# A change to a kernel

A Trainium2 kernel in raw Bass. Each change is traced through the code before it is run; then its result is given, and at the end why.

## The inputs

The reference program's inputs, by name, type and shape:

~~~text
x: float32 [16, 256, 256]
ctx_1024: float32 [16, 256, 256]
mask_BxSxS2_fk0: float32 [16, 256, 256]
L0_xattn_Wq: float32 [256, 256]
L0_xattn_bq: float32 [256]
L0_xattn_Wk: float32 [256, 256]
L0_xattn_bk: float32 [256]
L0_xattn_Wv: float32 [256, 256]
L0_xattn_bv: float32 [256]
L0_xattn_Wo: float32 [256, 256]
L0_xattn_bo: float32 [256]
L0_xattn_Wg: float32 [256, 256]
L0_xattn_bg: float32 [256]
L0_xattn_W1: float32 [1024, 256]
L0_xattn_b1: float32 [1024]
L0_xattn_W2: float32 [256, 1024]
L0_xattn_b2: float32 [256]
L0_xattn_g1: float32 [256]
L0_xattn_be1: float32 [256]
L0_xattn_g2: float32 [256]
L0_xattn_be2: float32 [256]
L1_xattn_ln1_s: float32 [256]
L1_xattn_ln1_b: float32 [256]
L1_xattn_sa_wq: float32 [256, 256]
L1_xattn_sa_wk: float32 [256, 256]
L1_xattn_sa_wv: float32 [256, 256]
L1_xattn_sa_wo: float32 [256, 256]
L1_xattn_ln2_s: float32 [256]
L1_xattn_ln2_b: float32 [256]
L1_xattn_ca_wq: float32 [256, 256]
L1_xattn_ca_wk: float32 [256, 256]
L1_xattn_ca_wv: float32 [256, 256]
L1_xattn_ca_wo: float32 [256, 256]
L1_xattn_ln3_s: float32 [256]
L1_xattn_ln3_b: float32 [256]
L1_xattn_mlp_w1: float32 [256, 1024]
L1_xattn_mlp_b1: float32 [1024]
L1_xattn_mlp_w2: float32 [1024, 256]
L1_xattn_mlp_b2: float32 [256]
~~~

## The kernel

This version passes the check below. Parts that the changes do not touch are left out, as marked.

~~~python
from contextlib import ExitStack
import concourse.bass as bass
from concourse import mybir
F32 = mybir.dt.float32
F32R = mybir.dt.float32r
BF16 = mybir.dt.bfloat16
ALU = mybir.AluOpType
ACT = mybir.ActivationFunctionType
AX_X = mybir.AxisListType.X
P = 128
B, S, D = 16, 256, 256
H, HD = 16, 16
FF = 1024
KC = D // P
TT = S // P
FT = FF // P
CH = 4
BLK = 32
NPASS = 3
MLP = (0, 2)
KEYED = (1, 2)
ALL = (0, 1, 2)
# ... lines 23 to 25 left out
NBLK = len(Q_PARTS)
ROWS = NBLK * HD
NSPLIT = 3
TOP = CH * NSPLIT
VW = HD + 1
HEAD = tuple(8 * (c // 2) + 2 * j + c % 2 for c in range(CH) for j in range(CH))
# ... lines 32 to 34 left out
WQ, WK, WV, WO, WG = range(5)
C_LN, C_LN2, C_BQ, C_BK, C_B1, NCOL = 0, 12, 20, 22, 24, 40
R_BV, R_BO, R_BG, R_B2, NROW = 0, 1, 2, 3, 5
UNITS = (("a", 0, (WQ, WK, WV)), ("a", 0, (WO, WG)), ("w1", 0, ()), ("w2", 0, ()),
# ... lines 39 to 53 stand in the diff
    def __init__(self, p, c, i=None):
        self.p, self.c, self.i, self.par = p, c, i, c % 2
        self.b = c if i is None else i * 2 + c
        self.first = i is None and c == 0
# ... lines 58 to 64 left out
        self.nxt2, self.nxt, self.cur = at(2), at(1), at(0)
        self.prev, self.old, self.older = at(-1), at(-2), at(-3)
# ... lines 67 to 75 left out
class Event:
    def __init__(self, sem, per=1, passes=ALL, credit=0):
        self.sem, self.per, self.passes, self.credit = sem, per, passes, credit
    def after(self, task, k=None):
        before = B * sum(q < task.p for q in self.passes)
        if task.p not in self.passes:
            return before * self.per + self.credit
        k = self.per if k is None else k
        const = (before + task.c) * self.per + k + self.credit
        return const if task.i is None else task.i * (2 * self.per) + const
class DmaEvent:
    def __init__(self, sems, dmas=1, passes=ALL, credit=0):
        self.sems, self.dmas, self.passes, self.credit = sems, dmas, passes, credit
    def of(self, task):
        return self.sems[task.par]
    def after(self, task):
        before = B * sum(q < task.p for q in self.passes)
        const = 16 * (self.dmas * ((before + task.c) // 2 + 1) + self.credit)
        return const if task.i is None else task.i * (16 * self.dmas) + const
def two_layers(nc, x, ctx, mask, wa, wm1, wm2, cols, rows, ident, out):
    with ExitStack() as es:
        def sb(name, shape, dt=F32):
            return es.enter_context(nc.sbuf_tensor(name, shape, dt))
        def sem(name):
            return es.enter_context(nc.semaphore(name))
        def ev(name, per=1, passes=ALL, credit=0):
            return Event(sem(name), per, passes, credit)
# ... lines 103 to 108 left out
        ident_sb = sb("ident_sb", [P, P])
        cols_sb = sb("cols_sb", [P, NCOL])
        rows_sb = sb("rows_sb", [P, NROW, D])
# ... lines 112 to 116 left out
        tf_a, tf_b = sb("tf_a", [P, KC, S]), sb("tf_b", [P, KC, S])
        xt_hi, xt_lo = sb("xt_hi", [P, KC, S], F32R), sb("xt_lo", [P, KC, S], F32R)
# ... lines 119 to 121 left out
        q_f, k_f = sb("q_f", [P, KC, S]), sb("k_f", [P, KC, S])
        q_part, k_part = sb("q_part", [P, 3, KC, S], BF16), sb("k_part", [P, 3, KC, S], BF16)
        q_stack, k_stack = sb("q_stack", [ROWS + TOP, 2, H, S], BF16), sb("k_stack", [ROWS + TOP, 2, H, S], BF16)
        v_sb = sb("v_sb", [P, 2, TT, H, VW])
        prob = sb("prob", [P, 4, TT, S])
        neg_max = sb("neg_max", [P, 4, TT])
        top = sb("top", [P, 2, TT, CH])
        top_part = sb("top_part", [P, 2, TT, CH, NSPLIT], BF16)
        top_rest = sb("top_rest", [P, TT, CH])
        zeros = sb("zeros", [P, TT, CH])
# ... lines 132 to 135 left out
        o_q = sb("o_q", [P, CH, S // BLK, BLK])
        rden = sb("rden", [P, CH, S // BLK])
        o_n = sb("o_n", [P, KC, S // BLK, BLK])
        o_f = sb("o_f", [P, KC, S])
        ot_hi, ot_lo = sb("ot_hi", [P, KC, S], F32R), sb("ot_lo", [P, KC, S], F32R)
# ... lines 141 to 143 left out
        x2t_hi, x2t_lo = sb("x2t_hi", [P, KC, S], F32R), sb("x2t_lo", [P, KC, S], F32R)
# ... lines 145 to 149 left out
        s_ps = es.enter_context(nc.psum_tensor("s_ps", [P, 2, 512], F32))
        t_ps = es.enter_context(nc.psum_tensor("t_ps", [P, 2, 512], F32))
        o_ps = es.enter_context(nc.psum_tensor("o_ps", [P, 512], F32))
        m_ps = es.enter_context(nc.psum_tensor("m_ps", [P, 512], F32))
        d_ps = es.enter_context(nc.psum_tensor("d_ps", [P, 2, 512], F32))
        x_mid = nc.dram_tensor("x_mid", (2, B, S, D), F32, kind="Internal").ap()
# ... lines 156 to 159 left out
        passed = sem("passed")
# ... lines 161 to 164 left out
        q_written, k_written = dev("q_written", KC), dev("k_written", KC)
        stacked, stored = dev("stacked", 2 * NBLK), dev("stored", credit=1)
        xt_mm, ct_mm, x2t_mm = ev("xt_mm"), ev("ct_mm", 1, (0,)), ev("x2t_mm", 1, MLP)
        q_mm, k_mm, v_mm = ev("q_mm"), ev("k_mm"), ev("v_mm")
        s_mm, t_mm, pv_mm = ev("s_mm", H), ev("t_mm", H, (0,)), ev("pv_mm", CH)
# ... lines 170 to 175 stand in the diff
        top_row, e_done = ev("top_row", CH, KEYED), ev("e_done", H, KEYED)
        h_done = ev("h_done", 4, MLP)
        setup, chosen, zeroed = sem("setup"), sem("chosen"), sem("zeroed")
        causal_made, unit_hi, unit_lo = sem("causal_made"), sem("unit_hi"), sem("unit_lo")
# ... lines 180 to 196 stand in the diff
            return (st.cur, h - back) if h >= back else (st.prev, h - back + H)
        def head_at(st, h, lag, passes):
            t, ht = earlier_head(st, h, lag)
            return (t, ht) if has(t, passes) else (None, 0)
        def chunk_at(st, h, back=0):
            for t, n in ((st.cur, h), (st.prev, h + H)):
                n -= (PV_LAG[t.p] if t else 0) + back
                if t and n % CH == 0 and 0 <= n < H:
                    return t, n // CH
            return None, 0
# ... lines 207 to 233 left out
        def _(sp):
# ... lines 235 to 241 left out
            def slot(st, h):
# ... lines 243 to 323 left out
                if h == 15 and has(st.old, MLP):
                    sp.wait_ge(y_done.sem, y_done.after(st.old))
                    sp.sem_inc(passed, 1)
                    dst = x_mid[0, st.old.b] if st.old.p == 0 else out[st.old.b]
# ... lines 328 to 333 left out
        def _(pe):
            mm = nc.tensor.matmul
# ... lines 336 to 342 left out
            def flip(dst, src):
                for k in range(KC):
                    for t in range(TT):
                        last = nc.tensor.transpose(dst[:, k * S + t * P:k * S + (t + 1) * P],
                                                   src[:, t, k * P:(k + 1) * P], ident_sb[:, :])
                return last
            def features(bank, w, src_hi, src_lo):
                for m in range(KC):
                    c = slice(m * P, (m + 1) * P)
                    last = product(d_ps[:, bank, m * S:(m + 1) * S],
                                   [(w_hi[:, w, k, c], w_lo[:, w, k, c], src_hi[:, k, :], src_lo[:, k, :])
                                    for k in range(KC)])
                return last
# ... lines 356 to 364 stand in the diff
                    c = slice(t * P, (t + 1) * P)
                    last = product(d_ps[:, bank, t * D:(t + 1) * D],
                                   [(a_hi[:, k, c], a_lo[:, k, c], w_hi[:, w, k, :], w_lo[:, w, k, :])
                                    for a_hi, a_lo, w in sources for k in range(KC)],
                                   opens and t == 0, closes and t == TT - 1)
                return last
            def weights(task, units):
                if task.first:
                    pe.wait_ge(unit_hi, units[task.p] + 1)
                    pe.wait_ge(unit_lo, units[task.p] + 1)
            def scores(st, h):
                t = st.cur
                if h == 0:
                    pe.wait_ge(stacked.of(t), stacked.after(t))
                before, hb = earlier_head(st, h, 2)
                if before:
# ... lines 381 to 388 stand in the diff
                before, hb = (t, h - 2) if h >= 2 else (st.prev if t is st.cur else st.old, h + H - 2)
                if before and h % 2:
                    pe.wait_ge(pt_odd.sem, pt_odd.after(before, hb // 2 + 1))
                elif before:
                    pe.wait_ge(pt_even.sem, pt_even.after(before, hb // 2 + 1))
# ... lines 394 to 399 left out
            def top_rows(st, t, c):
                pe.wait_ge(top_3.sem, top_3.after(t, c + 1))
                before = st.prev if t is st.cur else st.old
# ... lines 403 to 411 left out
            def keyed_scores(st, t, h):
# ... lines 413 to 417 left out
                before, hb = (t, h - 2) if h >= 2 else (st.prev if t is st.cur else st.old, h + H - 2)
# ... lines 419 to 424 left out
                for k in range(TT):
                    lo = P if (t.p == 1 and k) else 0
# ... lines 427 to 432 left out
            def values(st, t, c):
                if c == 0:
                    pe.wait_ge(v_done.sem, v_done.after(t))
                    before = st.prev if t is st.cur else st.old
                else:
                    before = t
# ... lines 439 to 449 left out
                if before:
                    pe.wait_ge(o_done.sem, o_done.after(before, (c - 1) % CH + 1))
                for k in range(TT):
# ... lines 453 to 469 stand in the diff
                    pe.wait_ge(x2_hat_done.sem, x2_hat_done.after(st.old))
                    if st.nxt:
                        pe.wait_ge(xt_f.sem, xt_f.after(st.nxt))
                    elif has(st.older, MLP):
                        pe.wait_ge(x2t_f.sem, x2t_f.after(st.older))
# ... lines 475 to 481 stand in the diff
                    elif st.cur:
                        pe.wait_ge(v_done.sem, v_done.after(st.cur))
                    features(1, WQ, xt_hi, xt_lo).then_inc(q_mm.sem, 1)
                kv = (ct_hi, ct_lo) if has(st.nxt, (2,)) else (xt_hi, xt_lo)
                if h == 3 and has(st.nxt):
                    if has(st.nxt, (2,)):
                        pe.wait_ge(ct_landed.of(st.nxt), ct_landed.after(st.nxt))
                    if st.cur:
                        pe.wait_ge(k_done.sem, k_done.after(st.cur))
# ... lines 491 to 496 stand in the diff
                        pe.wait_ge(x2t_f.sem, x2t_f.after(st.old))
                    else:
                        pe.wait_ge(xt_f.sem, xt_f.after(st.nxt))
                    flip(m_ps, c_in).then_inc(ct_mm.sem, 1)
                if 5 <= h <= 8 and has(st.old, MLP):
# ... lines 502 to 515 stand in the diff
                    else:
                        pe.wait_ge(h_done.sem, h_done.after(st.old, n - 1))
                    for f in range(2):
                        c = slice((2 * n + f) * P, (2 * n + f + 1) * P)
                        last = product(d_ps[:, n % 2, f * S:(f + 1) * S],
# ... lines 521 to 533 stand in the diff
                    bank_1_free(st)
                    by_token(1, [(ct_hi, ct_lo, WG)], closes=False)
                if has(st.prev) and h == O_AT[st.prev.p]:
                    t = st.prev
                    pe.wait_ge(ot_h.sem, ot_h.after(t))
                    pe.wait_ge(ot_l.sem, ot_l.after(t))
# ... lines 540 to 543 left out
                if h in W2_AT and has(st.old, MLP):
                    part = W2_AT.index(h)
# ... lines 546 to 551 left out
                    for t, f, n in terms[part * each:(part + 1) * each]:
# ... lines 553 to 555 left out
                        last = mm(d_ps[:, 0, t * D:(t + 1) * D], lhs, rhs, start=(f == 0 and n == 0),
                                  stop=(f == FT - 1 and n == 2))
                    if part == len(W2_AT) - 1:
# ... lines 559 to 566 stand in the diff
                        pe.wait_ge(xt_f.sem, xt_f.after(st.nxt))
                    flip(m_ps, x_in[:, st.nxt2.par]).then_inc(xt_mm.sem, 1)
                t, ht = head_at(st, h, T_LAG, KEYED)
                if t:
                    keyed_scores(st, t, ht)
# ... lines 572 to 576 left out
        def _(act):
# ... lines 578 to 585 left out
            def probs(st, h):
                t = st.cur
                act.wait_ge(u_done.sem, u_done.after(t, h + 1))
                for q in range(TT):
                    last = nc.scalar.activation(prob[:, h % 4, q, :], prob[:, h % 4, q, :], ACT.Exp,
                                                bias=neg_max[:, h % 4, q:q + 1], scale=-1.0)
# ... lines 592 to 598 left out
            def top_copies(t, c):
                act.wait_ge(top_mm.sem, top_mm.after(t, c + 1))
                first = HEAD[CH * c]
# ... lines 602 to 652 stand in the diff
                    if st.old:
                        act.wait_ge(x2t_h.sem, x2t_h.after(st.old))
                        act.wait_ge(x2t_l.sem, x2t_l.after(st.old))
                        act.wait_ge(ct_l.sem, ct_l.after(st.old))
                    nc.scalar.activation(tf_b[:, :, :], m_ps[:, :].rearrange("p (k s) -> p k s", k=KC), ACT.Copy)\
                        .then_inc(ct_f.sem, 1)
                if 6 <= h <= 9 and has(st.old, MLP):
# ... lines 660 to 663 left out
                        act.wait_ge(h_l.sem, h_l.after(st.old, n - 1))
                    for f in range(2):
                        c = C_B1 + FT * MLP.index(st.old.p) + 2 * n + f
# ... lines 667 to 678 stand in the diff
                    ring_free(act, st, t, ht)
                    nc.scalar.activation(prob_t[:, ht % 8], t_ps[:, 0, :], ACT.Copy).then_inc(pt_even.sem, 1)
                if has(st.cur, (0,)):
# ... lines 682 to 684 left out
        def _(dve):
            v = nc.vector
            v.memset(o_ps[:, :], 0.0).then_inc(setup, 1)
            dve.wait_ge(const_landed, 48)
            v.tensor_scalar(cols_sb[:, C_BQ:C_BQ + KC], cols_sb[:, C_BQ:C_BQ + KC], -0.25, None, ALU.mult)\
                .then_inc(setup, 1)
            v.memset(v_sb[:, :, :, :, HD:VW], 1.0).then_inc(setup, 1)
# ... lines 692 to 699 stand in the diff
                if t.p == 2:
                    v.tensor_reduce(top[:, h // CH % 2, :, h % CH], s_ps[:, h % 2, :].rearrange("p (q k) -> p q k", q=TT),
                                    AX_X, ALU.min).then_inc(u_done.sem, 1)
                    return
                before, hb = earlier_head(st, h, 4)
# ... lines 705 to 710 left out
                dve.sem_inc(passed, 1)
                for q in range(TT):
                    n = (q + 1) * P if t.p == 1 else S
                    bias = causal[:, q, 0:n] if t.p == 1 else bias_sb[:, t.par, q, 0:n]
                    least = top[:, h // CH % 2, q, h % CH:h % CH + 1] if t.p == 1 else neg_max[:, h % 4, q:q + 1]
# ... lines 716 to 735 stand in the diff
                last.then_inc(done.sem, 1)
            def aggregate(task, st_t, mv_t, ve_t, eps, stats_done, mv_done, ve_done):
                dve.wait_ge(stats_done.sem, stats_done.after(task))
                dve.sem_inc(passed, 1)
# ... lines 740 to 742 left out
                dve.wait_ge(mv_done.sem, mv_done.after(task))
                v.tensor_scalar(ve_t[:, :], mv_t[:, :, 1], eps, None, ALU.add).then_inc(ve_done.sem, 1)
            def normalise(dst, src, mv_t, rstd_t, done):
                for t in range(TT):
# ... lines 747 to 761 stand in the diff
                                               o_q[:, 2 * g:2 * g + 2, :, 0:HD],
                                               rden[:, 2 * g:2 * g + 2].unsqueeze(3)
# ... lines 764 to 804 stand in the diff
                        dve.wait_ge(ct_stored.of(st.old), ct_stored.after(st.old))
                    v.tensor_copy(ct_hi[:, :, :], tf_b[:, :, :]).then_inc(ct_h.sem, 1)
                if 7 <= h <= 10 and has(st.old, MLP):
# ... lines 808 to 818 stand in the diff
                        dve.wait_ge(ln_mv.sem, ln_mv.after(st.nxt))
                    statistics(x_in[:, st.nxt2.par], stats, ln_stats)
                if h == 10 and has(st.nxt2):
                    if st.nxt:
# ... lines 823 to 841 stand in the diff
                if has(st.prev) and h == O_AT[st.prev.p] + 1:
                    t = st.prev
                    dve.wait_ge(proj_mm.sem, proj_mm.after(t))
# ... lines 845 to 867 left out
                if h == 15 and has(st.old, MLP):
# ... lines 869 to 872 left out
                    v.tensor_tensor(y_sb[:, :, :], d_ps[:, 0, :].rearrange("p (t d) -> p t d", t=TT),
                                    x2[:, st.old.par], ALU.add).then_inc(y_done.sem, 1)
                if has(st.cur):
                    score_guard(st, h)
                t, ht = head_at(st, h, LAG, (0,))
                if t and ht % 2:
# ... lines 879 to 885 stand in the diff
                    v.tensor_copy(xt_hi[:, :, :], tf_a[:, :, :]).then_inc(xt_h.sem, 1)
                if st.s is not None:
                    for u in UNIT_AT.get((st.s, h), ()):
# ... lines 889 to 895 left out
        def _(pool):
# ... lines 897 to 901 left out
                            pattern=[[P, TT], [-1, S]], channel_multiplier=1).then_inc(causal_made, 1)
            g.memset(later[:, :], 0.0).then_inc(causal_made, 1)
# ... lines 904 to 909 stand in the diff
            pool.wait_ge(causal_made, 6)
            def sub(dst, a, b, done):
                if b.dtype == F32R:
                    b = b.bitcast(F32)
# ... lines 914 to 931 stand in the diff
                if h == 6 and has(st.nxt):
                    pool.wait_ge(k_p2.sem, k_p2.after(st.nxt))
                    sub(k_part[:, 2], k_f[:, :, :], k_part[:, 1], k_p3.sem)
                if h == 6 and has(st.prev, (0,)):
                    pool.wait_ge(ct_h.sem, ct_h.after(st.prev))
                    sub(ct_lo[:, :, :], tf_b[:, :, :], ct_hi[:, :, :], ct_l.sem)
                if 7 <= h <= 10 and has(st.old, MLP):
                    n = h - 7
                    pool.wait_ge(h_h.sem, h_h.after(st.old, n + 1))
                    sub(h_lo[:, 2 * n:2 * n + 2, :], h_f[:, n % 2], h_hi[:, 2 * n:2 * n + 2, :], h_l.sem)
# ... lines 942 to 950 stand in the diff
                    g.tensor_tensor(x2[:, st.old.par], x2[:, st.old.par], per_token(r), ALU.add)\
                        .then_inc(x2b_done.sem, 1)
                if h == 10 and has(st.nxt2):
                    pool.wait_ge(ln_ve.sem, ln_ve.after(st.nxt2))
# ... lines 955 to 960 left out
                if st.s is not None:
                    for u in UNIT_AT.get((st.s, h), ()):
                        pool.wait_ge(unit_hi, u + 1)
                        _, place, hi, lo = unit_io(u)
# ... lines 965 to 995 left out
~~~

## The check

Each version is built for the chip and then run in the instruction-level simulator with its race detector on. The run must end, and the outputs must be finite and agree with the reference within bounds. A version can fail by a data race, a semaphore race, a deadlock, NaN or inf, wrong values, a read of memory that it has not written, or a refusal by the build. The simulator fills memory that was never written with NaN and refuses most reads of bytes that still belong to an earlier tile. The race detector takes semaphore waits and drains, with what follows from them, as order. Queue order serves between TensorE's matmuls and transposes, except in the row-tile case below; on another engine it does not order a compute instruction's write after an earlier compute instruction's read, whatever the distance. It also counts as data races, when nothing orders them, two engines on one PSUM bank and 32-partition quadrant, reads included; two matmuls from different row tiles of one tiling mode into one bank and quadrant; and two Pool instructions in which different Q7 cores both read or both write the same 16 partitions, the cores being counted from each operand's start partition. A wait on an engine's compute instruction covers its earlier compute instructions. Most reads of SBUF or PSUM bytes last written under another tensor's name are refused, padding included.

## Change 1, to the kernel above

~~~diff
--- before.py
+++ after.py
@@ -39,15 +39,17 @@
          ("a", 1, (WQ, WK, WV)), ("a", 1, (WO,)), ("w1", 1, ()), ("w2", 1, ()),
          ("a", 2, (WQ, WK, WV)), ("a", 2, (WO,)))
 LAG = 3
-T_LAG, E_LAG = 6, 7
-PV_LAG = (8, 11, 11)
-V_AT = 10
+R_LAG, T_LAG, E_LAG = 6, 7, 8
+PV_LAG = (8, 12, 12)
+V_AT = (4, 10, 10)
+NORM_AT = 10
 UNIT_AT = {(-2, 14): (0,), (-1, 13): (1,), (0, 3): (2,), (0, 12): (3,),
            (14, 12): (4,), (16, 13): (5,), (17, 9): (6,), (17, 14): (7,), (30, 12): (8,), (32, 13): (9,)}
 UNIT_LOAD_AT = {(-2, 2): 0, (-1, 0): 1, (-1, 14): 2, (0, 5): 3, (1, 0): 4, (15, 0): 5, (17, 1): 6, (17, 11): 7,
                 (18 - 1, 15): 8, (31, 0): 9}
 UNIT_QKV, UNIT_O = {0: 0, 1: 4, 2: 8}, {0: 1, 1: 5, 2: 9}
-GATE_AT, W2_AT = 12, (11, 12, 14)
+FIRST = (0,)
+GATE_AT, W2_AT = 10, (11, 12, 14)
 O_AT = (13, 14, 13)
 UNIT_W1, UNIT_W2 = {0: 2, 2: 6}, {0: 3, 2: 7}
 class Task:
@@ -170,6 +172,10 @@
         top_mm, st_mm = ev("top_mm", CH, KEYED), ev("st_mm", H, KEYED)
         proj_mm = ev("proj_mm")
         w1_mm, w2_mm = ev("w1_mm", 4, MLP), ev("w2_mm", 1, MLP)
+        ot_mm, o2t_mm = ev("ot_mm", TT, FIRST), ev("o2t_mm", 1, FIRST)
+        o_tok, rden_tok = ev("o_tok", TT, FIRST), ev("rden_tok", TT, FIRST)
+        xt_h, ct_h, x2t_h = (ev(n, 1, FIRST) for n in ("xt_h", "ct_h", "x2t_h"))
+        q_p1, k_p1 = ev("q_p1", 1, FIRST), ev("k_p1", 1, FIRST)
         xt_f, ct_f, x2t_f = ev("xt_f"), ev("ct_f", 1, (0,)), ev("x2t_f", 1, MLP)
         q_done, k_done = ev("q_done"), ev("k_done")
         p_done, pt_even = ev("p_done", H, (0,)), ev("pt_even", H // 2, (0,))
@@ -180,17 +186,20 @@
         ln_stats, ln_mv, ln_ve, x_hat = ev("ln_stats"), ev("ln_mv"), ev("ln_ve"), ev("x_hat")
         ln2_stats, ln2_mv = ev("ln2_stats", 1, MLP), ev("ln2_mv", 1, MLP)
         ln2_ve, x2_hat_done = ev("ln2_ve", 1, MLP), ev("x2_hat_done", 1, MLP)
-        xt_h, ct_h, x2t_h, ot_h = ev("xt_h"), ev("ct_h", 1, (0,)), ev("x2t_h", 1, MLP), ev("ot_h")
-        q_p1, q_p2, k_p1, k_p2 = ev("q_p1"), ev("q_p2"), ev("k_p1"), ev("k_p2")
+        ot_h = ev("ot_h")
+        q_p2, k_p2 = ev("q_p2"), ev("k_p2")
         v_done, u_done, pt_odd = ev("v_done"), ev("u_done", H), ev("pt_odd", H // 2, (0,))
         top_1, top_r, top_2, top_3 = (ev(f"top_{n}", CH, KEYED) for n in ("1", "r", "2", "3"))
-        bias_done, rden_done, o_norm = ev("bias_done", 1, (0,)), ev("rden_done"), ev("o_norm")
+        bias_done, rden_done, o_norm = ev("bias_done", 1, (0,)), ev("rden_done", 1, KEYED), ev("o_norm", 1, KEYED)
         o_done, ot_f = ev("o_done", CH), ev("ot_f")
         x2_done, h_h, y_done = ev("x2_done"), ev("h_h", 4, MLP), ev("y_done", 1, MLP, credit=1)
         ln_rstd, ln2_rstd = ev("ln_rstd"), ev("ln2_rstd", 1, MLP)
         xt_l, ct_l, x2t_l, ot_l = ev("xt_l"), ev("ct_l", 1, (0,)), ev("x2t_l", 1, MLP), ev("ot_l")
         q_r, q_p3, k_r, k_p3 = ev("q_r"), ev("q_p3"), ev("k_r"), ev("k_p3")
         res_done, x2b_done, h_l = ev("res_done", 1, (0,)), ev("x2b_done", 1, MLP), ev("h_l", 4, MLP)
+        o_t, o_sb = o_q.rearrange("p c b w -> p c (b w)"), o_n.rearrange("p k b w -> p k (b w)")
+        def head_of(task, h):
+            return HEAD[h] if task.p else h
         def has(task, passes=ALL):
             return task is not None and task.p in passes
         def earlier_head(st, h, back):
@@ -356,9 +365,9 @@
             def bank_1_free(st):
                 if st.nxt:
                     pe.wait_ge(v_done.sem, v_done.after(st.nxt))
-                elif has(st.old, MLP):
+                if has(st.old, MLP) and not has(st.nxt, KEYED):
                     pe.wait_ge(h_done.sem, h_done.after(st.old))
-                else:
+                elif not st.nxt:
                     pe.wait_ge(x2_done.sem, x2_done.after(st.old))
             def by_token(bank, sources, opens=True, closes=True):
                 for t in range(TT):
@@ -381,8 +390,8 @@
                     pe.wait_ge(u_done.sem, u_done.after(before, hb + 1))
                 for q in range(TT):
                     n = (q + 1) * P if t.p == 1 else S
-                    last = mm(s_ps[:, h % 2, q * S:q * S + n], q_stack[0:ROWS, t.par, HEAD[h], q * P:(q + 1) * P],
-                              k_stack[0:ROWS, t.par, HEAD[h], 0:n], start=True, stop=True)
+                    last = mm(s_ps[:, h % 2, q * S:q * S + n], q_stack[0:ROWS, t.par, head_of(t, h), q * P:(q + 1) * P],
+                              k_stack[0:ROWS, t.par, head_of(t, h), 0:n], start=True, stop=True)
                 last.then_inc(s_mm.sem, 1)
             def transposed_probs(t, h, st):
                 pe.wait_ge(p_done.sem, p_done.after(t, h + 1))
@@ -453,17 +462,28 @@
                     lo = P if (t.p == 1 and k) else 0
                     for j in range(CH):
                         h = CH * c + j
-                        last = mm(o_ps[32 * j:32 * j + VW, lo:S], v_sb[:, t.par, k, HEAD[h], :],
+                        last = mm(o_ps[32 * j:32 * j + VW, lo:S], v_sb[:, t.par, k, head_of(t, h), :],
                                   prob_t[:, h % 8, k * S:k * S + S - lo], start=(k == 0), stop=(k == TT - 1),
                                   tile_position=(0, 32 * j))
                 last.then_inc(pv_mm.sem, 1)
+            def head_tokens(st, q):
+                t = st.prev
+                if q == 0:
+                    pe.wait_ge(o_done.sem, o_done.after(t))
+                    pe.wait_ge(ct_f.sem, ct_f.after(t))
+                else:
+                    pe.wait_ge(o_tok.sem, o_tok.after(t, 1))
+                for c in range(CH):
+                    last = nc.tensor.transpose(m_ps[:, c * P:(c + 1) * P], o_t[:, c, q * P:(q + 1) * P],
+                                               ident_sb[:, :])
+                last.then_inc(ot_mm.sem, 1)
             def slot(st, h):
                 if has(st.cur):
                     scores(st, h)
                 t, ht = head_at(st, h, LAG, (0,))
                 if t:
                     transposed_probs(t, ht, st)
-                t, ht = head_at(st, h, CH + 1, KEYED)
+                t, ht = head_at(st, h, R_LAG, KEYED)
                 if t and ht % CH == 0:
                     top_rows(st, t, ht // CH)
                 if h == 1 and has(st.old, MLP):
@@ -475,7 +495,8 @@
                     flip(m_ps, x2_hat).then_inc(x2t_mm.sem, 1)
                 if h == 2 and has(st.nxt):
                     weights(st.nxt, UNIT_QKV)
-                    pe.wait_ge(xt_h.sem, xt_h.after(st.nxt))
+                    rounded = xt_h if st.nxt.p == 0 else xt_f
+                    pe.wait_ge(rounded.sem, rounded.after(st.nxt))
                     pe.wait_ge(xt_l.sem, xt_l.after(st.nxt))
                     if st.old:
                         pe.wait_ge(x2_done.sem, x2_done.after(st.old))
@@ -491,6 +512,9 @@
                     if st.older:
                         pe.wait_ge(y_done.sem, y_done.after(st.older))
                     features(0, WK, *kv).then_inc(k_mm.sem, 1)
+                if has(st.nxt, FIRST) and h == V_AT[0]:
+                    pe.wait_ge(q_done.sem, q_done.after(st.nxt))
+                    by_token(1, [(*kv, WV)]).then_inc(v_mm.sem, 1)
                 if h == 4 and has(st.prev, (0,)):
                     pe.wait_ge(ctx_landed.of(st.prev), ctx_landed.after(st.prev))
                     if st.old:
@@ -502,14 +526,17 @@
                     n = h - 5
                     if n == 0:
                         weights(st.old, UNIT_W1)
-                        pe.wait_ge(x2t_h.sem, x2t_h.after(st.old))
+                        rounded = x2t_h if st.old.p == 0 else x2t_f
+                        pe.wait_ge(rounded.sem, rounded.after(st.old))
                         pe.wait_ge(x2t_l.sem, x2t_l.after(st.old))
                         if st.nxt:
                             pe.wait_ge(k_done.sem, k_done.after(st.nxt))
                         else:
                             pe.wait_ge(y_done.sem, y_done.after(st.older))
                     elif n == 1:
-                        if st.nxt:
+                        if has(st.nxt, FIRST):
+                            pe.wait_ge(v_done.sem, v_done.after(st.nxt))
+                        elif st.nxt:
                             pe.wait_ge(q_done.sem, q_done.after(st.nxt))
                         else:
                             pe.wait_ge(x2_done.sem, x2_done.after(st.old))
@@ -521,13 +548,18 @@
                                        [(w1_hi[:, k, c], w1_lo[:, k, c], x2t_hi[:, k, :], x2t_lo[:, k, :])
                                         for k in range(KC)])
                     last.then_inc(w1_mm.sem, 1)
-                if h == V_AT and has(st.nxt):
+                if h in (6, 8) and has(st.prev, FIRST):
+                    head_tokens(st, (h - 6) // 2)
+                if h == 10 and has(st.prev, FIRST):
+                    pe.wait_ge(o_tok.sem, o_tok.after(st.prev))
+                    flip(m_ps, o_sb).then_inc(o2t_mm.sem, 1)
+                if has(st.nxt, KEYED) and h == V_AT[st.nxt.p]:
                     if has(st.old, MLP):
                         pe.wait_ge(h_done.sem, h_done.after(st.old))
                     else:
                         pe.wait_ge(q_done.sem, q_done.after(st.nxt))
                     by_token(1, [(*kv, WV)]).then_inc(v_mm.sem, 1)
-                if h == GATE_AT and has(st.prev, (0,)):
+                if has(st.prev, FIRST) and h == (GATE_AT if has(st.nxt, FIRST) else GATE_AT + 2):
                     weights(st.prev, UNIT_O)
                     pe.wait_ge(ct_h.sem, ct_h.after(st.prev))
                     pe.wait_ge(ct_l.sem, ct_l.after(st.prev))
@@ -559,8 +591,8 @@
                         last.then_inc(w2_mm.sem, 1)
                 if h == 13 and has(st.nxt2):
                     pe.wait_ge(x_hat.sem, x_hat.after(st.nxt2))
-                    if has(st.prev, (0,)):
-                        pe.wait_ge(ct_f.sem, ct_f.after(st.prev))
+                    if has(st.prev, FIRST):
+                        pe.wait_ge(ot_f.sem, ot_f.after(st.prev))
                     elif has(st.old, MLP):
                         pe.wait_ge(x2t_f.sem, x2t_f.after(st.old))
                     elif st.nxt:
@@ -602,51 +634,66 @@
                 rows = q_stack[ROWS:ROWS + TOP, t.par, first:first + 2 * CH - 1:2, :]
                 nc.scalar.activation(rows, o_ps[ROWS:ROWS + TOP, S:2 * S].unsqueeze(1).to_broadcast([TOP, CH, S]),
                                      ACT.Copy).then_inc(top_row.sem, 1)
-            def affine(dst, col_g, col_b, done):
-                for k in range(KC):
-                    last = nc.scalar.activation(dst[:, k, :], m_ps[:, k * S:(k + 1) * S], ACT.Identity,
-                                                bias=cols_sb[:, col_b + k:col_b + k + 1],
-                                                scale=cols_sb[:, col_g + k:col_g + k + 1])
+            def affine(outs, col_g, col_b, done):
+                for out_t in outs:
+                    for k in range(KC):
+                        last = nc.scalar.activation(out_t[:, k, :], m_ps[:, k * S:(k + 1) * S], ACT.Identity,
+                                                    bias=cols_sb[:, col_b + k:col_b + k + 1],
+                                                    scale=cols_sb[:, col_g + k:col_g + k + 1])
                 last.then_inc(done.sem, 1)
             def slot(st, h):
                 t, ht = head_at(st, h, E_LAG, KEYED)
                 if t:
                     keyed_probs(st, t, ht)
-                t, ht = head_at(st, h, CH + 1, KEYED)
+                t, c = chunk_at(st, h, 1)
+                if has(t, FIRST):
+                    act.wait_ge(pv_mm.sem, pv_mm.after(t, c + 1))
+                    if c == 0 and st.prev:
+                        act.wait_ge(ot_mm.sem, ot_mm.after(st.prev))
+                    nc.scalar.activation(o_t[:, c, :], o_ps[:, 0:S], ACT.Copy).then_inc(o_done.sem, 1)
+                t, ht = head_at(st, h, R_LAG, KEYED)
                 if t and ht % CH == 0:
                     top_copies(t, ht // CH)
                 if h == 2 and has(st.old, MLP):
                     act.wait_ge(x2t_mm.sem, x2t_mm.after(st.old))
-                    if has(st.old, (0,)):
+                    if has(st.old, FIRST):
                         act.wait_ge(ct_h.sem, ct_h.after(st.old))
                         act.wait_ge(ct_l.sem, ct_l.after(st.old))
                     else:
                         act.wait_ge(x2t_l.sem, x2t_l.after(st.older if has(st.older, MLP) else Task(0, B - 1)))
                     c = C_LN2 + 4 * MLP.index(st.old.p)
-                    affine(tf_b, c, c + 2, x2t_f)
+                    affine((tf_b,) if st.old.p == 0 else (x2t_hi, tf_b), c, c + 2, x2t_f)
                 if h == 3 and has(st.nxt):
                     act.wait_ge(q_mm.sem, q_mm.after(st.nxt))
                     if st.cur:
                         act.wait_ge(q_p3.sem, q_p3.after(st.cur))
+                        if st.nxt.p:
+                            act.wait_ge(q_written.of(st.cur), q_written.after(st.cur))
+                    act.sem_inc(passed, 1)
                     if st.nxt.p == 0:
                         for m in range(KC):
                             last = nc.scalar.activation(q_f[:, m, :], d_ps[:, 1, m * S:(m + 1) * S], ACT.Identity,
                                                         bias=cols_sb[:, C_BQ + m:C_BQ + m + 1], scale=-0.25)
                     else:
-                        last = nc.scalar.activation(q_f[:, :, :], d_ps[:, 1, :].rearrange("p (m s) -> p m s", m=KC),
-                                                    ACT.Copy, scale=-0.25)
+                        for dst in (q_part[:, 0], q_f[:, :, :]):
+                            last = nc.scalar.activation(dst, d_ps[:, 1, :].rearrange("p (m s) -> p m s", m=KC),
+                                                        ACT.Copy, scale=-0.25)
                     last.then_inc(q_done.sem, 1)
                 if h == 4 and has(st.nxt):
                     act.wait_ge(k_mm.sem, k_mm.after(st.nxt))
                     if st.cur:
                         act.wait_ge(k_p3.sem, k_p3.after(st.cur))
+                        if st.nxt.p:
+                            act.wait_ge(k_written.of(st.cur), k_written.after(st.cur))
+                    act.sem_inc(passed, 1)
                     if st.nxt.p == 0:
                         for m in range(KC):
                             last = nc.scalar.activation(k_f[:, m, :], d_ps[:, 0, m * S:(m + 1) * S], ACT.Identity,
                                                         bias=cols_sb[:, C_BK + m:C_BK + m + 1])
                     else:
-                        last = nc.scalar.activation(k_f[:, :, :], d_ps[:, 0, :].rearrange("p (m s) -> p m s", m=KC),
-                                                    ACT.Copy)
+                        for dst in (k_part[:, 0], k_f[:, :, :]):
+                            last = nc.scalar.activation(dst, d_ps[:, 0, :].rearrange("p (m s) -> p m s", m=KC),
+                                                        ACT.Copy)
                     last.then_inc(k_done.sem, 1)
                 if h == 5 and has(st.prev, (0,)):
                     act.wait_ge(ct_mm.sem, ct_mm.after(st.prev))
@@ -667,12 +714,22 @@
                         last = nc.scalar.activation(h_f[:, n % 2, f, :], d_ps[:, n % 2, f * S:(f + 1) * S], ACT.Relu,
                                                     bias=cols_sb[:, c:c + 1])
                     last.then_inc(h_done.sem, 1)
+                if h == 11 and has(st.prev, FIRST):
+                    act.wait_ge(o2t_mm.sem, o2t_mm.after(st.prev))
+                    if st.nxt:
+                        act.wait_ge(xt_l.sem, xt_l.after(st.nxt))
+                    nc.scalar.activation(tf_a[:, :, :], m_ps[:, :].rearrange("p (k s) -> p k s", k=KC), ACT.Copy)\
+                        .then_inc(ot_f.sem, 1)
                 if h == 14 and has(st.nxt2):
                     act.wait_ge(xt_mm.sem, xt_mm.after(st.nxt2))
-                    if st.nxt:
+                    if has(st.prev, FIRST):
+                        act.wait_ge(ot_l.sem, ot_l.after(st.prev))
+                    elif st.nxt:
                         act.wait_ge(xt_l.sem, xt_l.after(st.nxt))
+                    if st.nxt and st.nxt2.p:
+                        act.wait_ge(v_mm.sem, v_mm.after(st.nxt))
                     c = C_LN + 4 * st.nxt2.p
-                    affine(tf_a, c, c + 2, xt_f)
+                    affine((tf_a,) if st.nxt2.p == 0 else (xt_hi, tf_a), c, c + 2, xt_f)
                 t, ht = head_at(st, h, LAG, (0,))
                 if t and ht % 2 == 0:
                     act.wait_ge(t_mm.sem, t_mm.after(t, ht + 1))
@@ -692,8 +749,6 @@
             v.tensor_copy(ident_bf[:, :], ident_sb[:, :]).then_inc(setup, 1)
             v.tensor_reduce(one_hot[ROWS:ROWS + TOP, :], ident_sb[ROWS:ROWS + TOP, ROWS:ROWS + TOP]
                             .rearrange("p (j n) -> p j n", n=NSPLIT), AX_X, ALU.add).then_inc(setup, 1)
-            v.memset(zeros[:, :, :], 0.0).then_inc(zeroed, 1)
-            dve.wait_ge(zeroed, 1)
             def score_guard(st, h):
                 t = st.cur
                 dve.wait_ge(s_mm.sem, s_mm.after(t, h + 1))
@@ -716,20 +771,6 @@
                     last = v.tensor_tensor_reduce(prob[:, h % 4, q, 0:n], s_ps[:, h % 2, q * S:q * S + n], bias,
                                                   1.0, HUGE, ALU.add, ALU.min, least)
                 last.then_inc(u_done.sem, 1)
-            def top_split(st, t, c):
-                dve.wait_ge(u_done.sem, u_done.after(t, CH * (c + 1)))
-                before, cb = (t, c - 2) if c >= 2 else (st.prev if t is st.cur else st.old, c + 2)
-                if has(before, KEYED):
-                    dve.wait_ge(top_mm.sem, top_mm.after(before, cb + 1))
-                src, part = top[:, c % 2], top_part[:, c % 2]
-                v.tensor_tensor(part[:, :, :, 0], src, zeros[:, :, :], ALU.add).then_inc(top_1.sem, 1)
-                dve.wait_ge(top_1.sem, top_1.after(t, c + 1))
-                v.tensor_tensor(top_rest[:, :, :], src, part[:, :, :, 0], ALU.subtract).then_inc(top_r.sem, 1)
-                dve.wait_ge(top_r.sem, top_r.after(t, c + 1))
-                v.tensor_tensor(part[:, :, :, 1], top_rest[:, :, :], zeros[:, :, :], ALU.add).then_inc(top_2.sem, 1)
-                dve.wait_ge(top_2.sem, top_2.after(t, c + 1))
-                v.tensor_tensor(part[:, :, :, 2], top_rest[:, :, :], part[:, :, :, 1], ALU.subtract)\
-                    .then_inc(top_3.sem, 1)
             def statistics(src, st_t, done):
                 for t in range(TT):
                     last = v.bn_stats(st_t[:, t, :], src[:, t, :])
@@ -747,15 +788,42 @@
                     last = v.tensor_scalar(dst[:, t, :], src[:, t, :], mv_t[:, t, 0:1], rstd_t[:, t:t + 1],
                                            ALU.subtract, ALU.mult)
                 last.then_inc(done.sem, 1)
+            def values_out(st):
+                dve.wait_ge(v_mm.sem, v_mm.after(st.nxt))
+                if st.prev:
+                    dve.wait_ge(pv_mm.sem, pv_mm.after(st.prev))
+                for k in range(TT):
+                    dst = v_sb[:, st.nxt.par, k, :, 0:HD]
+                    src = d_ps[:, 1, k * D:(k + 1) * D].rearrange("p (h d) -> p h d", d=HD)
+                    if st.nxt.p == 0:
+                        bv = rows_sb[:, R_BV, :].rearrange("p (h d) -> p h d", d=HD)
+                        last = v.tensor_tensor(dst, src, bv, ALU.add)
+                    else:
+                        last = v.tensor_copy(dst, src)
+                last.then_inc(v_done.sem, 1)
             def slot(st, h):
-                t, ht = head_at(st, h, CH, KEYED)
-                if t and ht % CH == 0:
-                    top_split(st, t, ht // CH)
-                if h == 9 and has(st.prev):
+                if h in (7, 9) and has(st.prev, FIRST):
+                    q = (h - 7) // 2
+                    dve.wait_ge(ot_mm.sem, ot_mm.after(st.prev, q + 1))
+                    if st.old:
+                        dve.wait_ge(o2t_mm.sem, o2t_mm.after(st.old))
+                    o = m_ps[:, :].rearrange("p (h w) -> p h w", w=32)
+                    den = rden[:, 2 * q:2 * q + 2, :].rearrange("p a h -> p (a h)")
+                    v.reciprocal(den, o[:, :, HD]).then_inc(rden_tok.sem, 1)
+                    dve.wait_ge(rden_tok.sem, rden_tok.after(st.prev, q + 1))
+                    v.tensor_tensor(o_sb[:, q, :].rearrange("p (h d) -> p h d", d=HD), o[:, :, 0:HD],
+                                    den.unsqueeze(2).to_broadcast([P, H, HD]), ALU.mult)\
+                        .then_inc(o_tok.sem, 1)
+                if h == 3 and has(st.old, FIRST):
+                    dve.wait_ge(x2t_f.sem, x2t_f.after(st.old))
+                    v.tensor_copy(x2t_hi[:, :, :], tf_b[:, :, :]).then_inc(x2t_h.sem, 1)
+                if has(st.prev, KEYED) and h == NORM_AT:
                     dve.wait_ge(o_done.sem, o_done.after(st.prev))
                     v.reciprocal(rden[:, :, :], o_q[:, :, :, HD]).then_inc(rden_done.sem, 1)
                     dve.wait_ge(rden_done.sem, rden_done.after(st.prev))
-                    if st.old:
+                    if has(st.old, FIRST):
+                        dve.wait_ge(o2t_mm.sem, o2t_mm.after(st.old))
+                    else:
                         dve.wait_ge(ot_f.sem, ot_f.after(st.old))
                     for g in range(KC):
                         last = v.tensor_tensor(o_n[:, g].rearrange("p b (c d) -> p c b d", d=HD),
@@ -764,41 +832,43 @@
                                                .to_broadcast([P, 2, S // BLK, HD]), ALU.mult)
                     last.then_inc(o_norm.sem, 1)
                 t, c = chunk_at(st, h, 1)
-                if t:
+                if has(t, KEYED):
                     dve.wait_ge(pv_mm.sem, pv_mm.after(t, c + 1))
                     last = st.prev if t is st.cur else st.old
-                    if c == 0 and last:
+                    if c == 0 and has(last, FIRST):
+                        dve.wait_ge(ot_mm.sem, ot_mm.after(last))
+                    elif c == 0:
                         dve.wait_ge(o_norm.sem, o_norm.after(last))
                     v.transpose(o_q[:, c].rearrange("p b w -> p (b w)"), o_ps[:, 0:S]).then_inc(o_done.sem, 1)
-                if h == 10 and has(st.prev):
+                if has(st.prev, KEYED) and h == NORM_AT + 1:
                     dve.wait_ge(o_norm.sem, o_norm.after(st.prev))
                     if st.old:
                         dve.wait_ge(ot_l.sem, ot_l.after(st.old))
                     v.transpose(o_f[:, :, :].rearrange("p k s -> p (k s)"),
                                 o_n[:, :].rearrange("p k b w -> p (k b w)")).then_inc(ot_f.sem, 1)
-                if h == 3 and has(st.old, MLP):
-                    dve.wait_ge(x2t_f.sem, x2t_f.after(st.old))
-                    v.tensor_copy(x2t_hi[:, :, :], tf_b[:, :, :]).then_inc(x2t_h.sem, 1)
                 if h == 3 and has(st.nxt, (0,)):
                     dve.wait_ge(mask_landed.of(st.nxt), mask_landed.after(st.nxt))
                     v.tensor_scalar(bias_sb[:, st.nxt.par], bias_sb[:, st.nxt.par], 1.0, -MASKED,
                                     ALU.subtract, ALU.mult).then_inc(bias_done.sem, 1)
-                if h == 4 and has(st.nxt):
+                if h == 4 and has(st.nxt, FIRST):
                     dve.wait_ge(q_done.sem, q_done.after(st.nxt))
                     if st.cur:
                         dve.wait_ge(q_written.of(st.cur), q_written.after(st.cur))
                     v.tensor_copy(q_part[:, 0], q_f[:, :, :]).then_inc(q_p1.sem, 1)
-                if h == 5 and has(st.nxt):
+                if h == 5 and has(st.nxt, FIRST):
                     dve.wait_ge(k_done.sem, k_done.after(st.nxt))
                     if st.cur:
                         dve.wait_ge(k_written.of(st.cur), k_written.after(st.cur))
                     v.tensor_copy(k_part[:, 0], k_f[:, :, :]).then_inc(k_p1.sem, 1)
+                if h == 5 and has(st.nxt):
                     dve.wait_ge(q_r.sem, q_r.after(st.nxt))
                     v.tensor_copy(q_part[:, 1], q_f[:, :, :]).then_inc(q_p2.sem, 1)
+                if has(st.nxt, FIRST) and h == V_AT[0] + 1:
+                    values_out(st)
                 if h == 6 and has(st.nxt):
                     dve.wait_ge(k_r.sem, k_r.after(st.nxt))
                     v.tensor_copy(k_part[:, 1], k_f[:, :, :]).then_inc(k_p2.sem, 1)
-                if h == 6 and has(st.prev, (0,)):
+                if h == 6 and has(st.prev, FIRST):
                     dve.wait_ge(ct_f.sem, ct_f.after(st.prev))
                     if st.old:
                         dve.wait_ge(proj_mm.sem, proj_mm.after(st.old))
@@ -808,11 +878,12 @@
                     n = h - 7
                     dve.wait_ge(h_done.sem, h_done.after(st.old, n + 1))
                     v.tensor_copy(h_hi[:, 2 * n:2 * n + 2, :], h_f[:, n % 2]).then_inc(h_h.sem, 1)
-                if h == 10 and has(st.prev):
+                if has(st.prev) and h == (12 if st.prev.p == 0 else NORM_AT + 1):
                     dve.wait_ge(ot_f.sem, ot_f.after(st.prev))
                     if st.old:
                         dve.wait_ge(proj_mm.sem, proj_mm.after(st.old))
-                    v.tensor_copy(ot_hi[:, :, :], o_f[:, :, :]).then_inc(ot_h.sem, 1)
+                    turned = tf_a if st.prev.p == 0 else o_f
+                    v.tensor_copy(ot_hi[:, :, :], turned[:, :, :]).then_inc(ot_h.sem, 1)
                 if h == 9 and has(st.nxt2):
                     dve.wait_ge(x_landed.of(st.nxt2), x_landed.after(st.nxt2))
                     if st.nxt:
@@ -823,19 +894,8 @@
                         dve.wait_ge(x_hat.sem, x_hat.after(st.nxt))
                         dve.wait_ge(ln_rstd.sem, ln_rstd.after(st.nxt))
                     aggregate(st.nxt2, stats, mv, ve, LN_EPS[st.nxt2.p], ln_stats, ln_mv, ln_ve)
-                if h == V_AT + 1 and has(st.nxt):
-                    dve.wait_ge(v_mm.sem, v_mm.after(st.nxt))
-                    if st.prev:
-                        dve.wait_ge(pv_mm.sem, pv_mm.after(st.prev))
-                    for k in range(TT):
-                        dst = v_sb[:, st.nxt.par, k, :, 0:HD]
-                        src = d_ps[:, 1, k * D:(k + 1) * D].rearrange("p (h d) -> p h d", d=HD)
-                        if st.nxt.p == 0:
-                            bv = rows_sb[:, R_BV, :].rearrange("p (h d) -> p h d", d=HD)
-                            last = v.tensor_tensor(dst, src, bv, ALU.add)
-                        else:
-                            last = v.tensor_copy(dst, src)
-                    last.then_inc(v_done.sem, 1)
+                if has(st.nxt, KEYED) and h == V_AT[st.nxt.p] + 1:
+                    values_out(st)
                 if h == 12 and has(st.nxt2):
                     dve.wait_ge(ln_rstd.sem, ln_rstd.after(st.nxt2))
                     normalise(x_in[:, st.nxt2.par], x_in[:, st.nxt2.par], mv, rstd, x_hat)
@@ -879,7 +939,7 @@
                     dve.wait_ge(t_mm.sem, t_mm.after(t, ht + 1))
                     ring_free(dve, st, t, ht)
                     v.tensor_copy(prob_t[:, ht % 8], t_ps[:, 1, :]).then_inc(pt_odd.sem, 1)
-                if h == 15 and has(st.nxt2):
+                if h == 15 and has(st.nxt2, FIRST):
                     dve.wait_ge(xt_f.sem, xt_f.after(st.nxt2))
                     if st.nxt:
                         dve.wait_ge(v_mm.sem, v_mm.after(st.nxt))
@@ -904,6 +964,8 @@
             pool.wait_ge(causal_made, 4)
             g.affine_select(out=later[:, :], in_=later[:, :], compare_op=ALU.is_ge, fill=MASKED, base=0,
                             pattern=[[1, P]], channel_multiplier=-1).then_inc(causal_made, 1)
+            g.memset(zeros[:, :, :], 0.0).then_inc(zeroed, 1)
+            pool.wait_ge(zeroed, 1)
             pool.wait_ge(const_landed, 48)
             g.tensor_tensor(rows_sb[:, R_BO, :], rows_sb[:, R_BO, :], rows_sb[:, R_BG, :], ALU.add)\
                 .then_inc(causal_made, 1)
@@ -914,18 +976,39 @@
                 g.tensor_tensor(dst, a, b, ALU.subtract).then_inc(done, 1)
             def per_token(row):
                 return rows_sb[:, row, :].unsqueeze(1).to_broadcast([P, TT, D])
+            def top_split(st, t, c):
+                pool.wait_ge(u_done.sem, u_done.after(t, CH * (c + 1)))
+                before, cb = (t, c - 2) if c >= 2 else (st.prev if t is st.cur else st.old, c + 2)
+                if has(before, KEYED):
+                    pool.wait_ge(top_mm.sem, top_mm.after(before, cb + 1))
+                src, part = top[:, c % 2], top_part[:, c % 2]
+                g.tensor_tensor(part[:, :, :, 0], src, zeros[:, :, :], ALU.add).then_inc(top_1.sem, 1)
+                pool.wait_ge(top_1.sem, top_1.after(t, c + 1))
+                g.tensor_tensor(top_rest[:, :, :], src, part[:, :, :, 0], ALU.subtract).then_inc(top_r.sem, 1)
+                pool.wait_ge(top_r.sem, top_r.after(t, c + 1))
+                g.tensor_tensor(part[:, :, :, 1], top_rest[:, :, :], zeros[:, :, :], ALU.add).then_inc(top_2.sem, 1)
+                pool.wait_ge(top_2.sem, top_2.after(t, c + 1))
+                g.tensor_tensor(part[:, :, :, 2], top_rest[:, :, :], part[:, :, :, 1], ALU.subtract)\
+                    .then_inc(top_3.sem, 1)
             def slot(st, h):
+                t, ht = head_at(st, h, CH, KEYED)
+                if t and ht % CH == 0:
+                    top_split(st, t, ht // CH)
                 if h == 15 and has(st.nxt2):
-                    pool.wait_ge(xt_h.sem, xt_h.after(st.nxt2))
+                    rounded = xt_h if st.nxt2.p == 0 else xt_f
+                    pool.wait_ge(rounded.sem, rounded.after(st.nxt2))
                     sub(xt_lo[:, :, :], tf_a[:, :, :], xt_hi[:, :, :], xt_l.sem)
                 if h == 3 and has(st.old, MLP):
-                    pool.wait_ge(x2t_h.sem, x2t_h.after(st.old))
+                    rounded = x2t_h if st.old.p == 0 else x2t_f
+                    pool.wait_ge(rounded.sem, rounded.after(st.old))
                     sub(x2t_lo[:, :, :], tf_b[:, :, :], x2t_hi[:, :, :], x2t_l.sem)
                 if h == 4 and has(st.nxt):
-                    pool.wait_ge(q_p1.sem, q_p1.after(st.nxt))
+                    rounded = q_p1 if st.nxt.p == 0 else q_done
+                    pool.wait_ge(rounded.sem, rounded.after(st.nxt))
                     sub(q_f[:, :, :], q_f[:, :, :], q_part[:, 0], q_r.sem)
                 if h == 5 and has(st.nxt):
-                    pool.wait_ge(k_p1.sem, k_p1.after(st.nxt))
+                    rounded = k_p1 if st.nxt.p == 0 else k_done
+                    pool.wait_ge(rounded.sem, rounded.after(st.nxt))
                     sub(k_f[:, :, :], k_f[:, :, :], k_part[:, 0], k_r.sem)
                     pool.wait_ge(q_p2.sem, q_p2.after(st.nxt))
                     sub(q_part[:, 2], q_f[:, :, :], q_part[:, 1], q_p3.sem)
@@ -942,9 +1025,10 @@
                 if h == 10 and has(st.prev, (0,)):
                     pool.wait_ge(res_landed.of(st.prev), res_landed.after(st.prev))
                     g.tensor_tensor(x_res[:, :, :], x_res[:, :, :], per_token(R_BO), ALU.add).then_inc(res_done.sem, 1)
-                if h == 10 and has(st.prev):
+                if has(st.prev) and h == (12 if st.prev.p == 0 else NORM_AT + 1):
                     pool.wait_ge(ot_h.sem, ot_h.after(st.prev))
-                    sub(ot_lo[:, :, :], o_f[:, :, :], ot_hi[:, :, :], ot_l.sem)
+                    turned = tf_a if st.prev.p == 0 else o_f
+                    sub(ot_lo[:, :, :], turned[:, :, :], ot_hi[:, :, :], ot_l.sem)
                 if h == 12 and has(st.old, MLP):
                     pool.wait_ge(x2_hat_done.sem, x2_hat_done.after(st.old))
                     r = R_B2 + MLP.index(st.old.p)
~~~

### Trace

**1. The hunks, in order.**
- Constants: `R_LAG, T_LAG, E_LAG = 6, 7, 8`, `PV_LAG` 8/12/12, `V_AT` per pass, `NORM_AT`, `FIRST`, `GATE_AT` 10.
- Events: new `ot_mm`, `o2t_mm`, `o_tok`, `rden_tok`; `xt_h`, `ct_h`, `x2t_h`, `q_p1`, `k_p1` for pass 0 only; `rden_done`, `o_norm` for keyed passes; views `o_t` of `o_q` and `o_sb` of `o_n`; `head_of`.
- PE: `bank_1_free`, head index in scores and values, `head_tokens` into `m_ps` at h 6 and 8, a flip of `o_sb` at 10, V at 4 for pass 0, gate at 10 or 12.
- ACT: `affine` writes several outputs, `o_t` copies from `o_ps`, `q_part`/`k_part` part 0 in keyed passes, `tf_a` from `m_ps` at 11.
- DVE: `top_split` and the zeros memset leave, per-token normalisation arrives, `values_out`.
- Pool: `zeros`, `top_split`, new waits, `ot_lo` from `tf_a` or `o_f`.

**2. Layout of pass 0.** `head_of` gives h. Values put head 4c+j at partitions 32j..32j+16 of `o_ps`. After the copy and the transpose, `m_ps[token, c*128 + 32j + d]` read as `p (h w)`, w=32, has h = 4c+j. Writing `o_sb[:, q]` as 16×16 gives natural feature order, and the flip puts features on partitions in the same natural order. For h=5: c=1, j=1, columns 160..176, features 80..95. The indices agree.

**3. Unwritten rows of `o_ps`?** The copy reads all 128 partitions, and matmuls write only 17 of each 32. `v.memset(o_ps[:, :], 0.0)` wrote the rest. PE waits `v_done`, a later DVE instruction, before values c=0; ACT waits `pv_mm`. That orders the memset before the copy, so the transposes meet zeros, not NaN.

**4. `m_ps` through one slot with prev in pass 0.** h 4 ct flip, h 5 ACT `ct_f`; h 6 `head_tokens` waits `o_done` and `ct_f`; h 7 DVE reads, `o_tok` 1; h 8 PE waits `o_tok.after(t, 1)`; h 9 DVE; h 10 flip waits `o_tok.after(st.prev)`; h 11 ACT `ot_f`; h 13 flip waits `ot_f`. Every change of engine on this bank has a wait. Four transposes fill 4×128 = 512 columns, one bank. Each DVE instruction has at most one PSUM tensor input, as the Trainium skill's PSUM page requires.

**5. `o_t`, `o_n`, `rden` reuse.** Lag 8 puts PV at h 8, 12, 0, 4 and ACT copies at 9, 13, 1, 5, so `o_done` is complete before h 6. The copy for c=0 at h 9 waits both `ot_mm` of prev, the last at PE h 8. `o_sb` and `rden` are rewritten only after `o2t_mm.after(st.old)`, which follows `o_tok` of that task. The first keyed task waits `ot_mm.after(last)` for `o_q` and `o2t_mm` for `o_n`; its `rden` write waits its own later `o_done`, which covers earlier DVE reads. The reciprocal's result is waited on by `rden_tok`, as the Trainium skill's VectorE page demands for a same-engine read after write.

**6. Can two engines' increments mix?** `o_done` and `ot_f` come from ACT in pass 0 and DVE afterwards. The first keyed `o_done` waits `pv_mm`, and PE values c=0 waited `o_done.after(before, 4)`, the last ACT count. The first keyed `ot_f` waits `ot_l.after(st.old)`, which follows ACT's last `ot_f`. The increments are in order.

**7. `d_ps`.** Pass-0 next task: q in bank 1 at h 2, `q_done` h 3, V at 4 waits `q_done`, `values_out` at 5, and W1 n=1 at 6 waits `v_done`. Gate at 10 waits `v_done` and all of `h_done` (ACT h 9). Nothing printed writes bank 1 before projection at 13; W2 uses bank 0. With a keyed next task, V is at 10, DVE at 11, gate at 12 on `v_done`. `values_out` waits `pv_mm.after(st.prev)`: chunk 3 is issued at h 4 for pass 0 and h 8 for keyed, each before the DVE slot. No cycle appears.

**8. `top_split` on Pool.** Does DVE overwrite `top[:, c % 2]` while Pool reads it? DVE's write for chunk c+2 begins at h = 4c+8 and waits only `s_mm`. PE issued those scores after `top_rows(c)` at 4c+6, which waited `top_3.after(t, c + 1)`, Pool's last step. For c=3: top rows at h 2 of the next slot, `top[1]` rewritten at h 4. So the read is behind `s_mm`. `top_rest` is rewritten after `top_1`, a Pool instruction later than every earlier reader. All operands start on one partition, so each Q7 core stays on its own 16; dependent Pool steps wait as well. `zeros` is written and waited by Pool.

**9. Shifted lags.** Keyed chunk c: split 4c+4, top rows 4c+6, head 4c scored at 4c+7, exp 4c+8; head 4c+3's exp is at 4c+11 and PV at 4c+12. Top rows c follow PV c-2 by two slots, the old spacing. From pass 0 to 1, ACT's last `o_ps` read is at h 5 and top rows c=0 at h 6; the PE wait for this bank is in left-out lines. The SP waits on `q_stack` are left out too; the last keyed score moves from h 5 to h 6.

**10. ACT's direct rounded writes.** `x2t_hi`: ACT waits `x2t_mm`, a PE flip after the older W1 matmuls, and `x2t_l` for Pool. `xt_hi`: ACT waits `v_mm.after(st.nxt)`, and `xt_l` either at 14 or already at 11. `q_part[:, 0]`: ACT waits `q_p3` and `q_written`; DVE's `q_p2` inherits both through `q_r`. k is alike. Each write has its readers behind it.

**11. `tf_a`.** ACT writes at 11 after `xt_l(nxt)`; DVE and Pool read at 12; the h 14 write waits `ot_l`. Projection at 13 waits `ot_h` and `ot_l`. PE's next x flip needs only `ot_f`. This chain runs forward slot by slot.

**12. Weighing.** No fault was met. The riskiest new access is Pool's read of `top` against DVE's rewrite, closed by `pe.wait_ge(top_3.sem, top_3.after(t, c + 1))` ahead of the scores whose `s_mm` DVE awaits. What remains open is the left-out `o_ps` and SP waits under the shifted lags. The forecast is that the version passes.

Verdict before the run: it passes the check (chance of passing: 80 in 100).

### Result

The version passed the check. It also gave the right result on a Trainium2 chip.

## Why change 1 passed

A near version failed with a data race:

~~~text
PsumBankConflict: PSUM bank conflict (core 0): Activation READ(d_ps) and the earlier PE WRITE(d_ps) both use PSUM bank 7, partitions 0-31, and nothing orders them: the earlier instruction is PE instruction #591 and engine Activation is only synchronized with PE instructions through #570.
Prior Instruction I-2024 :  PE Matmult out=[dt.float32@d_ps_set+512:[[1024, 128], [1, 256]]] in=[dt.float32r@w_lo_set+2304:[[2560, 128], [1, 256]], dt.float32r@ct_hl_set+256:[[1024, 128], [1, 128]]] start_tensor_calc=False stop_tensor_calc=False tile_size=(128, 128) tile_position=(0, 0) 
[cut]
~~~

From that version to this one:

~~~diff
--- before.py
+++ after.py
@@ -366,7 +366,7 @@
                 if st.nxt:
                     pe.wait_ge(v_done.sem, v_done.after(st.nxt))
-                elif has(st.old, MLP):
+                if has(st.old, MLP) and not has(st.nxt, KEYED):
                     pe.wait_ge(h_done.sem, h_done.after(st.old))
-                else:
+                elif not st.nxt:
                     pe.wait_ge(x2_done.sem, x2_done.after(st.old))
             def by_token(bank, sources, opens=True, closes=True):
@@ -560,5 +560,5 @@
                         pe.wait_ge(q_done.sem, q_done.after(st.nxt))
                     by_token(1, [(*kv, WV)]).then_inc(v_mm.sem, 1)
-                if h == GATE_AT and has(st.prev, (0,)):
+                if has(st.prev, FIRST) and h == (GATE_AT if has(st.nxt, FIRST) else GATE_AT + 2):
                     weights(st.prev, UNIT_O)
                     pe.wait_ge(ct_h.sem, ct_h.after(st.prev))
~~~

The delicate place is PSUM bank 1 of `d_ps` when the next task is in pass 0. The relu stage of W1 chunk 3 reads that bank on ACT at h 9, and the gate product writes it on PE at h 10.

In the kernel before the change V ran at h 10 and waited `h_done` when `st.old` was an MLP task, so the gate's `v_done` wait also covered the relu reads. V now runs at h 4, and its `v_done` comes before W1 chunk 1, the first in bank 1, which waits for it.

The near version waited `v_done` alone when `st.nxt` existed. Its printed matmul is the gate: `d_ps_set+512` is bank 1, `w_lo_set+2304` is WG (4·512) plus k=1 (256), and `ct_hl` is the other operand. The message does not name the ACT read; likely it is the relu copy of `d_ps[:, 1]` for an odd chunk. ACT was synchronized only through PE #570, before the gate's #591.

The line `if has(st.old, MLP) and not has(st.nxt, KEYED)` now adds `h_done`. With a keyed next task V still waits `h_done` itself when `st.old` is an MLP task, and the gate moves to h 12 behind `v_done`. The deciding rule, two engines unordered on one bank and quadrant, comes from the check's text, the message and the PSUM page.

The trace in hindsight. Step 7 decided it: in "Gate at 10 waits `v_done` and all of `h_done` (ACT h 9)", the `h_done` wait is the order that the near version lacked. Step 12 ranked the `top` handover between DVE and Pool as riskiest, while the run shows bank 1 to be a real one.

Step 11 says "PE's next x flip needs only `ot_f`"; that flip also waits `x_hat`. Step 8 says DVE "waits only `s_mm`"; for pass 1 further lines of `score_guard` are left out, so this rested on unseen code.

The open doubts of steps 9 and 12, the left-out `o_ps` and SP waits under the shifted lags, met no fault in the simulator run.

To carry over. When a change moves an instruction earlier, list the orders that its semaphore used to carry for others. Here V moved from h 10 to h 4, so `v_done` no longer covered the relu reads of the bank that the gate writes.
